# A change to a kernel

A Trainium2 kernel in raw Bass. Each change is traced through the code before it is run; then its result is given, and at the end why.

## The inputs

From the reference program:

~~~python
kernel_name = 'mk_seq_preln_d2_jaxref_r4_7e42b8'
~~~

The reference program's inputs, by name, type and shape:

~~~text
L0_attn_x: float32 [8, 1024, 256]
L0_attn_w_qkv: float32 [256, 768]
L0_attn_w_out: float32 [256, 256]
L0_ffn_proj: float32 [256, 16]
L0_ffn_C1: float32 [16, 128]
L0_ffn_Win1: float32 [257, 128]
L0_ffn_Wout1: float32 [1024, 128]
L0_ffn_C2: float32 [16, 128]
L0_ffn_Win2: float32 [1025, 128]
L0_ffn_Wout2: float32 [256, 128]
L1_attn_Wq_down: float32 [256, 1024]
L1_attn_Wk_down: float32 [256, 1024]
L1_attn_Wv_down: float32 [256, 1024]
L1_attn_Wq_up_c: float32 [64, 8]
L1_attn_Wq_up_e: float32 [64, 8]
L1_attn_Wk_up_c: float32 [64, 8]
L1_attn_Wk_up_e: float32 [64, 8]
L1_attn_Wv_up: float32 [64, 16]
L1_attn_Wc: float32 [256, 256]
L1_ffn_Ws1: float32 [256, 128]
L1_ffn_Ws2: float32 [128, 256]
L1_ffn_W1: float32 [8, 256, 128]
L1_ffn_W2: float32 [8, 128, 256]
L1_ffn_Wr: float32 [256, 8]
~~~

## The kernel

This version passes the check below. Parts that the changes do not touch are left out, as marked.

~~~python
import concourse.bass as bass
from concourse import mybir
from concourse.alu_op_type import AluOpType as ALU
from collections import namedtuple
from contextlib import ExitStack
F32 = mybir.dt.float32
BF16 = mybir.dt.bfloat16
F16 = mybir.dt.float16
I32 = mybir.dt.int32
ACT = mybir.ActivationFunctionType
AX = mybir.AxisListType
P = 128
# ... lines 13 to 49 left out
QRING, SRING = 4, 2
# ... lines 51 to 56 left out
WEIGHT_LOADS = 15
# ... lines 58 to 71 left out
def attention_passes():
    passes = [(0, 0, 0)]
    for b in range(B):
        passes.append((b, 0, 1))
# ... lines 76 to 100 left out
def projection(b, l, c):
    steps = ([] if l else [("after", ("stat", b, c))]) + normalisation(2 * l, b, c) + ([] if b else [("after", ("scb", l))])
    for m in range(2):
        for w in range(2):
            steps += [([("qk_", b, l, c, m, w)], "" if m or w else "+scratch"), ([("qk", b, l, c, m, w)], "")]
    old = values_before(b, l, c)
    if old:
        steps.append(("after", ("pv", UNIT[old[0], old[1], NG - 1, old[2]], TT - 1)))
# ... lines 109 to 111 left out
def splits(b, l, c, w):
    steps = []
    for m in range(2):
        steps.append(("after", ("qk", b, l, c, m, w)))
        steps += [([(kind, b, l, c, m, w)], "") for kind in (("rot", "add", "p0") if l else ()) + ("p2",)]
# ... lines 117 to 122 left out
def divided(u):
# ... lines 124 to 128 left out
    if k >= YT and g == 1:
        steps.append(("after", ("ao", *PASSES[k - YT], TPC // 2 - 1)))
# ... lines 131 to 146 left out
    before = [("after", ("out", n // NC, n % NC))] if n >= 0 else []
    return before + [([("load", b, c)], ""), ([("stat", b, c)], "")]
SETUP_TIME, SETUP_LOADED = 20.0, 20.0
TIMES = {
# ... lines 151 to 154 left out
    "xt": (0.44, ("ACT", 0.6)), "qk_": (0.86,), "qk": (0.86, ("ACT", 1.09)),
    "rot": (0.0, ("DVE", 0.75), ("POOL", 1.25)), "add": (0.0, ("POOL", 2.6)), "p0": (0.0, ("ACT", 0.63)),
# ... lines 157 to 190 left out
def windows():
    out = [([], projection(0, 0, 1), loaded(0, 0) + loaded(0, 1) + scaling(0) + projection(0, 0, 0) + [([("setup",)], "")] + scaling(1), []),
           ([(0, 0, 0)], [], loaded(1, 0) + projection(1, 0, 0), [])]
    for b in range(B):
# ... lines 195 to 199 left out
        if b == 0:
            out.append(([(0, 0, 1)], attended(0, 0, 0) + first_ffn(0, 0), first, []))
            out.append(([(1, 0, 0), (0, 1, 0)], attended(0, 0, 1) + first_ffn(0, 1), second, []))
        elif more:
            out.append(([(b, 0, 1)], attended(b, 0, 0) + first_ffn(b, 0), ahead, attended(b - 1, 1, 0) + second_ffn(b - 1, 0)))
            out.append(([(b - 1, 1, 1)], attended(b, 0, 1) + first_ffn(b, 1), first, []))
            out.append(([(b + 1, 0, 0)] + ([(b, 1, 0)] if b < B - 2 else []), [], second, seconds))
        else:
            out.append(([(b, 0, 1)], attended(b, 0, 0) + first_ffn(b, 0), [], []))
            out.append(([(b - 1, 1, 0), (b - 1, 1, 1)], attended(b, 0, 1) + first_ffn(b, 1), first + second, attended(b - 1, 1, 0) + second_ffn(b - 1, 0)))
            out.append(([(b, 1, 1)], [], [], seconds))
    out.append(([(B - 1, 1, 0)], [], [], attended(B - 1, 1, 1) + second_ffn(B - 1, 1)))
    out.append(([], [], [], attended(B - 1, 1, 0) + second_ffn(B - 1, 0)))
    return out
class Plan:
# ... lines 215 to 225 left out
    def put(self, item, end):
        self.order.append(item)
# ... lines 228 to 276 left out
    def give(self, n):
# ... lines 278 to 281 left out
        for item in items:
# ... lines 283 to 304 left out
            elif item[0] == "hid":
                self.st.append(time)
# ... lines 307 to 309 left out
            if item[0] == "mx":
                self.waiting.append((item[1], time + MARGIN))
# ... lines 312 to 346 left out
    def load_stack(self):
# ... lines 348 to 351 left out
        if start <= self.pe:
            self.order.append(("ld", u))
            self.loads[u] = self.transfer(start, 4, 3.6 if UNITS[u][3] else 2.4)
            self.next_load += 1
    def score(self):
# ... lines 357 to 363 left out
        for b in banks:
            end = self.on("DVE", self.pe + HOP, (0.21 if diagonal and n == 1 else 0.15) + n * width / 960)
            self.ring.append(end)
# ... lines 367 to 372 left out
    def max_rows(self):
# ... lines 374 to 377 left out
        self.ring.append(end)
# ... lines 379 to 390 left out
    def scores_t(self, u, j, h):
# ... lines 392 to 397 left out
        for b in banks:
            end = self.on("ACT", self.pe + HOP, 0.17 + n * (z - a) / 1200)
            self.st.append(end)
# ... lines 401 to 405 left out
        if h == PAIRS - n:
            self.stepped += 1
            self.held.append((u, j))
# ... lines 409 to 414 left out
    def weighing_time(self, u, j):
        b, l, g, c = UNITS[u]
        values = [("v", b, l, j // TPC, tp) for tp in range(TPC // 2)] if g == 0 else []
        if j == key_tiles(c)[-1] and u > 1:
            values.append(("os", u - 2))
# ... lines 420 to 430 left out
    def weigh(self, alone=True):
# ... lines 432 to 436 left out
        self.pvs.append(self.pe + HOP)
# ... lines 438 to 441 left out
def extra_time(item):
    if item[0] == "hid" and item[3] == 0:
        return TABLE
    if item[0] == "qk" and item[2]:
# ... lines 446 to 452 left out
def unit_work(u):
    c = UNITS[u][3]
    return sum(6 * (z - a) / 2400 + 0.2 for a, z in (query_range(j, c) for j in key_tiles(c)))
def score_work(u):
    return sum(2 * (packed(dict(score_parts(i))[p]) * dict(score_parts(i))[p] / 1000 + 0.12) for _, _, i, _, p in score_items(u))
# ... lines 458 to 488 left out
def program_order():
# ... lines 490 to 494 left out
    for u in range(len(UNITS)):
        starts.append(total)
# ... lines 497 to 501 left out
    def size(chain):
        return sum(TIMES[item[0]][0] for step in chain if step[0] != "after" for item in step[0])
# ... lines 504 to 506 left out
    while main or todo or any(plan.chains) or plan.held:
# ... lines 508 to 516 left out
        if begin:
# ... lines 518 to 520 left out
            whole, passed = rule.pace * sum(unit_work(u) for u in units), 0.0
            window_end = position + sum(PAIRS // packed_t(j, UNITS[u][3]) for u in units for j in key_tiles(UNITS[u][3]))
# ... lines 523 to 536 left out
        if pair is not None:
            choices.append((pair, rule.pair, plan.weigh_pair, ()))
        elif time is not None:
            choices.append((time, SINGLE, plan.weigh, ()))
        if plan.waiting:
            choices.append((max(plan.waiting[0][1], plan.ring_time()), MAX_ROWS, plan.max_rows, ()))
        for n in range(SPLITS, OUTPUTS + 1):
            if plan.head(n):
                choices.append((plan.chain_time(n), 9, "wait", ()))
        if plan.may_load(plan.next_load):
            choices.append((max(plan.parts[key] for key in needed(plan.next_load)), 9, "wait", ()))
        for n in range(MAINS):
            time = plan.chain_time(n)
            if time is not None and not takes_time(plan.head(n)):
                choices.append((time, 9, "wait", ()))
            elif time is not None:
                due = not main or given[n] * whole <= passed * sizes[n]
                burst = "gelu" in plan.locks and plan.locks["gelu"] == n
                if time < NEVER:
                    choices.append((time, BURST if burst else rule.due if due else rule.chain, "chain", (n,)))
        time = plan.score_time()
        if time is not None:
            time = max(time, plan.busy["DVE"] - rule.ahead_dve)
            choices.append((time, rule.late if late(plan.s_unit, len(plan.s_items)) > 0 else rule.fed if plan.busy['DVE'] - now < rule.feed_dve else rule.s, plan.score, ()))
        if main and "gelu" not in plan.locks and position < window_end:
            time = plan.scores_t_time(*main[0])
            if time is not None:
                time = max(time, plan.busy["ACT"] - rule.ahead_act)
                choices.append((time, rule.fed_st if plan.busy['ACT'] - now < rule.feed_act else rule.st, "st", main[0]))
# ... lines 566 to 570 left out
        can = [choice for choice in choices if choice[0] <= now + 0.02 and choice[2] != "wait"]
# ... lines 572 to 584 left out
            if j == 0 and h == 0:
                begins[u] = plan.pe
            plan.scores_t(u, j, h)
            position += 1
            c = UNITS[u][3]
            line = starts[u] + DENSE * unit_work(u) * (j * PAIRS + h + packed_t(j, c)) / (PAIRS * len(key_tiles(c)))
            a, z = query_range(j, c)
            passed += 2 * packed_t(j, c) * (1.5 * (z - a) / 2400 + 0.05)
        else:
            what()
        if what != "wait":
            gap = 0.0
    order = plan.order
    last = max(n for n, item in enumerate(order) if item[0] == "gate")
    plan.take(("flag",))
    FINISH.append(plan.pe)
    PLACE.update(plan.place)
    return order[:last + 1] + [("flag",)] + order[last + 1:]
def choice_mode(plan, choice):
    what, args = choice[2], choice[3]
    if what == "chain":
        step = plan.head(args[0])
        kind = step[0][0][0]
    elif what == "st" or what == plan.score:
        kind = "s"
    elif what == plan.max_rows:
        kind = "mt"
    else:
        kind = "pv"
    return MODES.get(kind, "strips")
EARLY = True
PLACE = {}
FINISH = []
ORDER = program_order()
def ordinals(*kinds):
    index = {}
    for item in ORDER:
# ... lines 622 to 627 stand in the diff
ROPE = ordinals("rot")
ADD = ordinals("add")
PART2 = ordinals("p2")
PART0 = {}
for _item in ORDER:
    if _item[0] == "p0" or _item[0] == "qk" and _item[2] == 0:
        PART0[_item[1:]] = len(PART0)
LN = ordinals("rstd")
VAR = {}
for _kind, *_key in ORDER:
    if _kind == "stat":
        VAR[(0, *_key)] = len(VAR)
    elif _kind == "ao" and _key[3] == TPC // 2 - 1:
        VAR[1 + 2 * _key[1], _key[0], _key[2]] = len(VAR)
    elif _kind == "fo" and _key[2] == TPC // 2 - 1:
        VAR[2, _key[0], _key[1]] = len(VAR)
ENT = ordinals("epow")
MT = ordinals("mt")
MOST = ordinals("most")
STORED = ordinals("os")
DIVIDED = ordinals("dv")
KEEP = ordinals("keep")
UP = ordinals("up")
DIAGONAL, COUNTED = {}, 0
for _item in ORDER:
    if _item[0] == "st" and _item[2] // TPC == UNITS[_item[1]][3]:
        COUNTED += 1
        DIAGONAL[_item[1:3]] = COUNTED
def last_transposed(u, j):
    return ("st", u, j, PAIRS - packed_t(j, UNITS[u][3]), 1)
PASS = {key: n for n, key in enumerate(PASSES)}
LAST_UNIT = {key: UNIT[key[0], key[1], NG - 1, key[2]] for key in PASSES}
def plan_transposed():
    before, kept, readers, last = {}, {}, {}, {}
    for item in ORDER:
        kind = item[0]
        if kind == "xt" and item[4] == 0:
# ... lines 665 to 669 left out
        if kind in ("qk", "v"):
            readers["xt", 2 * item[2], item[1], item[3]] = item
        elif kind in ("lg", "h1"):
            readers["xt", 1, item[1], item[2]] = item
        elif kind in ("rt", "up"):
# ... lines 675 to 683 left out
def transformer_kernel(nc, x_d, w_qkv_d, w_out_d, proj_d, c1_d, win1_d, wout1_d, c2_d, win2_d, wout2_d,
# ... lines 685 to 687 left out
    with ctx:
# ... lines 689 to 696 left out
        scratch = sb("scratch", [P, QRING + SRING, BANK])
# ... lines 698 to 758 left out
        qf = [scratch[:, i] for i in range(QRING)]
        qs = [scratch[:, QRING + i] for i in range(SRING)]
# ... lines 761 to 766 left out
        down = flat[:, 0:3 * KD * H * L].rearrange("p (w k n) -> p w k n", w=3, k=KD)
        dT = flat[:, 3 * KD * H * L:].rearrange("p (i d) -> p i d", d=D)
        early = ffn[:, 5:9].rearrange("p a n -> p (a n)")
        wo1_s = early[:, 0:O].rearrange("p (o r) -> p o r", r=R)
        wo2_s = early[:, O:O + KD * R].rearrange("p (o r) -> p o r", r=R)
        up = early[:, O + KD * R:O + KD * R + 3 * 2 * DH].rearrange("p (w n) -> p w n", w=3)
        wT = x[:, X_SLOTS - 1].rearrange("p t d -> p (t d)")[:, 0:2 * D].rearrange("p (a d) -> p a d", a=2)
        q_d = [[nc.dram_tensor(f"q_{b}_{l}", [H, DH, KP, T], F16) for l in range(2)] for b in range(B)]
        k_d = [[nc.dram_tensor(f"k_{b}_{l}", [H, DH, KP, T], F16) for l in range(2)] for b in range(B)]
        o_d = nc.dram_tensor("o", [len(UNITS), P, BANK], F32)
        inverse_d = nc.dram_tensor("inverse_sums", [len(UNITS), P, STRIP], F32)
        kept_d = nc.dram_tensor("kept", [B, NC, P, KD, BANK], F32)
        ps = ctx.enter_context(nc.psum_tensor("ps", [P, 8 * BANK], F32))
        bank = [ps[:, BANK * b:BANK * (b + 1)] for b in range(8)]
        o_bank = bank[O_BANK]
        t_bank = [bank[b] for b in BANKS]
        def sem(name):
            return ctx.enter_context(nc.semaphore(name))
        ready0 = sem("ready0")
        up_zeroed = sem("up_zeroed")
        qkv_loaded = sem("qkv_loaded")
        fold_loaded = sem("fold_loaded")
        w_loaded = sem("w_loaded")
        w_full = sem("w_full")
        w_drained = [sem("w_drained_act"), sem("w_drained_dve")]
        x_loaded = [sem(f"x_loaded{i}") for i in range(X_SLOTS)]
        out_done = [sem(f"out_done{i}") for i in range(X_SLOTS)]
        full = [sem(f"tile_full{i}") for i in range(len(BANKS))]
        drained = [sem(f"tile_drained{i}") for i in range(len(BANKS))]
        ln_var = sem("ln_var")
        ln_root = sem("ln_root")
        ln_rstd = sem("ln_rstd")
        xn_ready = sem("xn_ready")
        halves_swapped = sem("halves_swapped")
        largest_ready = sem("largest_ready")
        factor_ready = sem("factor_ready")
        weights_scaled = sem("weights_scaled")
# ... lines 804 to 810 stand in the diff
        stk_loaded = [sem(f"stk_loaded{i}") for i in range(NBUF)]
        m_loaded = sem("m_loaded")
        most_ready = sem("most_ready")
        mx_ready = sem("mx_ready")
        p_ready = sem("p_ready")
        pv_done = sem("pv_done")
        o_drained = sem("o_drained")
        o_stored = [sem(f"o_stored{i}") for i in range(2)]
        o_loaded = sem("o_loaded")
        inverted = sem("inverted")
        inverse_stored = sem("inverse_stored")
        inverse_loaded = sem("inverse_loaded")
        y_ready = sem("y_ready")
        ent_var = sem("ent_var")
        ent_rstd = sem("ent_rstd")
        delta_ready = sem("delta_ready")
        root_ready = sem("root_ready")
        a_ready = sem("a_ready")
        gap_ready = sem("gap_ready")
        egap_ready = sem("egap_ready")
        relu_ready = sem("relu_ready")
        hq_ready = sem("hq_ready")
        kept = sem("kept")
        flag_ready = sem("flag_ready")
        main_done = sem("main_done")
        dve_chain = sem("dve_chain")
        pool_chain = sem("pool_chain")
        g_loaded = sem("g_loaded")
        g_in = sem("g_in")
        g_up = sem("g_up")
        g_relu = sem("g_relu")
        g_square = sem("g_square")
        g_down = sem("g_down")
        g_add = sem("g_add")
        g_out = sem("g_out")
        def written(eng, key):
            b, n = PLACE[key]
            eng.wait_ge(full[b], n + 1)
        def arrived(eng, key):
            written(eng, key)
            return t_bank[PLACE[key][0]]
        def read_out(key):
            return drained[PLACE[key][0]]
        def in_sbuf(eng, key):
            b, n = PLACE[key]
            eng.wait_ge(drained[b], n + 1)
        def parts_in_dram(eng, o):
            eng.wait_ge(parts_stored[o % PRING], 32 * (o // PRING + 1))
        def tokens(d, b, c):
            return d[b, BANK * c:BANK * (c + 1), :].rearrange("(t p) d -> p t d", p=P)
        g_w1 = stk_k[:].rearrange("p a h t -> p (a h t)").bitcast(F32)[:, 0:NE * KD * FE]\
            .rearrange("p (e k f) -> p e k f", e=NE, k=KD)
        g_w2 = stk_k[:].rearrange("p a h t -> p (a h t)").bitcast(F32)[:, NE * KD * FE:NE * KD * FE + NE * D]\
            .rearrange("p (e d) -> p e d", e=NE)
        ROUTED = [(b, c, e) for b in range(B) for c in range(NC) for e in range(NE)]
        sorted_up = [item[1:] for item in UP]
        block = ctx.enter_context(nc.Block())
        @block.sync
        def _(sp):
            def load_x(b, c):
                n, i = NC * b + c, x_slot(b, c)
                if n >= X_SLOTS:
                    sp.wait_ge(out_done[i], 16 * (n // X_SLOTS))
                elif n == X_SLOTS - 1:
                    sp.wait_ge(w_drained[0], SETUP_COPIES[0])
                    sp.wait_ge(w_drained[1], SETUP_COPIES[1])
                sp.dma_start(x[:, i], tokens(x_d, b, c)).then_inc(x_loaded[i], 16)
            def store_parts(b, l, c, m, w):
                o = PROJ["qk", b, l, c, m, w]
                sp.wait_ge(parts_ready, PART2["p2", b, l, c, m, w] + 1)
                src, stored = parts[:, o % PRING], parts_stored[o % PRING]
                heads, cols = slice(MH * m, MH * (m + 1)), slice(BANK * c, BANK * (c + 1))
                rows = (k_d if w else q_d)[b][l][heads, :, :, cols].rearrange("h d p t -> (h d) p t")
# ... lines 884 to 889 stand in the diff
                b, l, g, c = UNITS[u]
                for k in range(c + 1):
                    for w in range(2):
                        parts_in_dram(sp, PROJ["qk", b, l, k, g // 2, w])
                if u >= NBUF:
                    written(sp, last_transposed(u - NBUF, key_tiles(UNITS[u - NBUF][3])[-1]))
                loaded, i, n = stk_loaded[u % NBUF], u % NBUF, BANK * (c + 1)
                for r in range(2):
                    heads, rows = slice(HG * g + r, HG * (g + 1), 2), slice(HALF * r, HALF * r + ROWS_S)
                    q = q_d[b][l][heads, :, :, BANK * c:BANK * (c + 1)].rearrange("h d p t -> (d p) h t")
                    sp.dma_start(stk_q[rows, i], q).then_inc(loaded, 16)
                    k = k_d[b][l][heads, :, :, 0:n].rearrange("h d p t -> (d p) h t")
                    sp.dma_start(stk_k[rows, i, :, 0:n], k).then_inc(loaded, 16)
            def load_max(u):
                in_sbuf(sp, ("mt", u))
                for r in range(2):
                    rows = slice(HALF * r + ROWS_S, HALF * r + ROWS)
                    sp.dma_start(stk_q[rows, u % NBUF], mT[NP * PAIRS * r:NP * PAIRS * (r + 1)]).then_inc(m_loaded, 16)
            def store_o(u):
                sp.wait_ge(o_drained, u + 1)
                sp.dma_start(o_d[u], oT[:, u % 2]).then_inc(o_stored[u % 2], 16)
            def load_o(u):
                b, l, g, c = UNITS[u]
                k, kd = PASS[b, l, c], g // 2
                for v in (u - 1, u):
                    sp.wait_ge(o_stored[v % 2], 16 * (v // 2 + 1))
                if k >= YT and kd == 0:
                    written(sp, ("ao", *PASSES[k - YT], TPC // 2 - 1))
                if DIVIDED["dv", u]:
                    sp.wait_ge(y_ready, DIVIDED["dv", u])
                strips = o_d[u - 1:u + 1].rearrange("u (h s) n -> (u h) s n", s=STRIP)
                sp.dma_start(yT[:, k % YT, kd], strips[:, 0:DH]).then_inc(o_loaded, 16)
                sp.dma_start(sums[:], strips[:, DH].rearrange("h (a n) -> h a n", n=STRIP)).then_inc(o_loaded, 16)
            def store_inverse(u):
                sp.wait_ge(inverted, DIVIDED["dv", u] + 1)
                sp.dma_start(inverse_d[u], sums[:]).then_inc(inverse_stored, 16)
# ... lines 926 to 929 left out
            def keep(b, c):
                for kd in range(KD):
                    in_sbuf(sp, ("xt", 3, b, c, kd))
                sp.dma_start(kept_d[b, c], turned[:, turned_slot(("xt", 3))]).then_inc(kept, 16)
            def store_x(b, c):
                in_sbuf(sp, ("down", b, c, 1))
# ... lines 936 to 939 left out
            for w, d in enumerate((wqd_d, wkd_d, wvd_d)):
                sp.dma_start(down[:, w], d.rearrange("(k p) n -> p k n", p=P)).then_inc(fold_loaded, 16)
            sp.dma_start(wo1_s, wout1_d.rearrange("(o p) r -> p o r", p=P)).then_inc(fold_loaded, 16)
            sp.dma_start(wo2_s, wout2_d.rearrange("(o p) r -> p o r", p=P)).then_inc(fold_loaded, 16)
            sp.wait_ge(up_zeroed, 1)
            hd = DH // 2
            for odd in range(2):
                part = up[L * odd:L * (odd + 1), :, DH * odd:DH * (odd + 1)]
                sp.dma_start(part[:, 0, 0:hd], wquc_d).then_inc(fold_loaded, 16)
                sp.dma_start(part[:, 0, hd:DH], wque_d).then_inc(fold_loaded, 16)
                sp.dma_start(part[:, 1, 0:hd], wkuc_d).then_inc(fold_loaded, 16)
                sp.dma_start(part[:, 1, hd:DH], wkue_d).then_inc(fold_loaded, 16)
                sp.dma_start(part[:, 2], wvu_d).then_inc(fold_loaded, 16)
            sp.wait_ge(pool_chain, 9)
            for r in range(2):
                here, there = slice(HALF * r, HALF * (r + 1)), slice(HALF * (1 - r), HALF * (2 - r))
                sp.dma_start(ident_x[here], ident_b[there]).then_inc(halves_swapped, 16)
                sp.dma_start(mask_x[here], mask_b[there, BANK - P:BANK]).then_inc(halves_swapped, 16)
            weights = [
                (wo[0][:], w_out_d.rearrange("(k p) n -> p k n", p=P)),
                (projw[:, :, 0:E0], proj_d.rearrange("(k p) n -> p k n", p=P)),
                (c12[0:E0], c1_d), (c12[STRIP:STRIP + E0], c2_d),
                (win1[:], win1_d[0:D, :].rearrange("(k p) r -> p k r", p=P)),
                (bias1[:], win1_d[D:D + 1, :].rearrange("a r -> r a")),
                (win2[:], win2_d[0:O, :].rearrange("(o p) r -> p o r", p=P)),
                (bias2[:], win2_d[O:O + 1, :].rearrange("a r -> r a")),
                (wo[1][:], wc_d.rearrange("(k p) n -> p k n", p=P)),
                (projw[:, :, E0:E0 + NE], wr_d.rearrange("(k p) n -> p k n", p=P)),
                (ws1[:], ws1_d.rearrange("(k p) f -> p k f", p=P)),
                (ws2[:], ws2_d), (cos[:], cos_d), (sin[:], sin_d), (kidx[:], kidx_d),
            ]
            assert len(weights) == WEIGHT_LOADS
            late = [weights]
            def load_weights():
                for dst, src in late[0]:
                    sp.dma_start(dst, src).then_inc(w_loaded, 16)
            for kind, *key in ORDER:
# ... lines 977 to 982 stand in the diff
                    load_stack(*key)
                    if key == [1]:
                        load_weights()
                elif kind == "mt":
                    load_max(*key)
                elif kind == "os":
                    store_o(*key)
                elif kind == "ol":
                    load_o(*key)
                elif kind == "rs":
                    store_inverse(*key)
                elif kind == "rl":
                    load_inverse(*key)
                elif kind == "keep":
                    keep(*key)
                elif kind == "out":
                    store_x(*key)
            for i in range(X_SLOTS):
                n = len([1 for b in range(B) for c in range(NC) if x_slot(b, c) == i])
                sp.wait_ge(out_done[i], 16 * n)
            sp.wait_ge(kept, 16 * NC * B)
            sp.wait_ge(flag_ready, 1)
            routed = sp.value_load(flag_i[:], min_val=0, max_val=1)
            with sp.If(routed > 0):
                sp.wait_ge(main_done, 3)
                sp.dma_start(g_w1, w1_d.rearrange("e (k p) f -> p e k f", p=P)).then_inc(g_loaded, 16)
                sp.dma_start(g_w2, w2_d.rearrange("e p d -> p e d")).then_inc(g_loaded, 16)
                for n in range(NC * B):
                    b, c = n // NC, n % NC
                    sp.dma_start(x[:, 0], tokens(out_d, b, c)).then_inc(g_in, 16)
                    sp.dma_start(turned[:, 0], kept_d[b, c]).then_inc(g_in, 16)
                    sp.wait_ge(g_add, NE * (n + 1))
                    sp.dma_start(tokens(out_d, b, c), x[:, 0]).then_inc(g_out, 16)
                    sp.wait_ge(g_out, 16 * (n + 1))
        @block.tensor
        def _(pe):
            def claim(key):
# ... lines 1020 to 1028 left out
            def need_xT(n, b, c):
                for kd in range(KD):
                    in_sbuf(pe, ("xt", n, b, c, kd))
# ... lines 1032 to 1050 left out
            def project_qk(kd, b, l, c, m, w):
                key = ("qk", b, l, c, m, w)
                if kd == 0:
                    if l not in scaled:
                        scaled.append(l)
# ... lines 1056 to 1104 left out
            first_packed = [item[1:] for item in ORDER if item[0] == "s" and packed(dict(score_parts(item[2]))[item[4]]) > 1]
# ... lines 1106 to 1127 left out
            def weigh_values(u, j):
# ... lines 1129 to 1131 left out
                else:
                    in_sbuf(pe, last_transposed(u, j))
                if j == 0 and u:
                    pe.wait_ge(o_drained, u)
                if g == 0 and j % TPC == 0:
                    for tp in range(TPC // 2):
                        in_sbuf(pe, ("v", b, l, j // TPC, tp))
# ... lines 1139 to 1161 left out
            def by_tokens_again(key, source):
                in_sbuf(pe, source)
# ... lines 1164 to 1171 left out
            def gates(b, c, n):
                in_sbuf(pe, ("at", b, c))
# ... lines 1174 to 1184 left out
            def hidden(b, c, o):
                if o == 0:
                    in_sbuf(pe, ("h1", b, c))
                pt, done = claim(("hid", b, c, o))
                in_strips(pt, wout1T[:, P * o:P * (o + 1)], z1, True, True).then_inc(done, 1)
            def second_product(b, c, k):
                in_sbuf(pe, ("hid", b, c, k))
# ... lines 1192 to 1195 left out
            def last_product(b, c, tp):
                in_sbuf(pe, ("z", b, c))
# ... lines 1198 to 1201 left out
            def expert_down(b, c, tp):
                in_sbuf(pe, ("up", b, c))
# ... lines 1204 to 1257 left out
            for item in ORDER:
# ... lines 1259 to 1265 left out
                elif kind in ("qk_", "qk"):
                    project_qk(kind == "qk", *key)
# ... lines 1268 to 1279 left out
                elif kind in ("ao_", "ao"):
                    pe.wait_ge(w_loaded, 16 * WEIGHT_LOADS)
# ... lines 1282 to 1329 left out
        def _(act):
# ... lines 1331 to 1340 left out
            def normalised(n, b, c, a):
                i, src = NC * n + c, x[:, x_slot(b, c)]
                if a == 0:
# ... lines 1344 to 1347 left out
                    normed.append((n, b, c))
# ... lines 1349 to 1351 left out
            def copy_q(item):
                b, l, c, m, w = item[1:]
                o = PROJ[item]
                if o >= QRING:
                    act.wait_ge(parts_ready, QRING * (o // QRING))
# ... lines 1357 to 1361 left out
                act.activation(qf[o % QRING], pt, ACT.Copy).then_inc(read_out(item), 1)
            def part0(*key):
                o = PROJ["qk", *key]
                if o >= PRING:
                    parts_in_dram(act, o - PRING)
                act.wait_ge(rope_ready, ADD["add", *key] + 1)
                act.activation(parts[:, o % PRING, 0], qf[o % QRING], ACT.Copy).then_inc(part0_ready, 1)
# ... lines 1369 to 1407 left out
            def copy_narrow(item):
                if last_narrow:
                    written(act, last_narrow[-1])
                last_narrow.append(("logit" if item[0] == "lg" else "route", *item[1:]))
# ... lines 1412 to 1437 left out
            for item in ORDER:
# ... lines 1439 to 1443 left out
                elif kind == "qk":
# ... lines 1445 to 1486 left out
        @block.gpsimd
        def _(pool):
            n = 0
            def done(ins):
                nonlocal n
                n += 1
                ins.then_inc(pool_chain, 1)
                pool.wait_ge(pool_chain, n)
            done(pool.memset(ident[:], 0.0))
            done(pool.affine_select(out=ident[:], in_=ident[:], compare_op=ALU.not_equal, fill=1.0, base=0,
                                    pattern=[[-1, P]], channel_multiplier=1))
            pool.sem_inc(ready0, 1)
            done(pool.memset(neg_half[:], -0.5))
            done(pool.memset(half[:], 0.5))
            done(pool.memset(ident_b[:], 0.0))
            done(pool.memset(mask_b[:], 0.0))
            done(pool.affine_select(out=ident_b[:], in_=ident_b[:], compare_op=ALU.not_equal, fill=1.0, base=0,
                                    pattern=[[-1, P]], channel_multiplier=1))
            masks = pool.affine_select(out=mask_b[:, BANK - P:BANK], in_=mask_b[:, BANK - P:BANK], compare_op=ALU.is_ge, fill=NEG, base=0,
                                       pattern=[[-1, P]], channel_multiplier=1)
            done(masks)
            done(pool.tensor_copy(ident_h[:], ident[:]))
            done(pool.memset(stk_k[HALF + 32:P, 0:2, :, :], -2.0 ** MAX_SHIFT))
            pool.sem_inc(ready0, 1)
            def inverse_root(n, b, c):
                i = NC * n + c
                pool.wait_ge(ln_var, VAR[n, b, c] + 1)
                pool.tensor_tensor(rstd[:, i], veps[:, i], neg_half[:], ALU.pow).then_inc(ln_root, 1)
                pool.wait_ge(ln_root, LN["rstd", n, b, c] + 1)
                pool.tensor_tensor(shift[:, i], minus[:, i], rstd[:, i], ALU.mult).then_inc(ln_rstd, 1)
            def in_halves(out, one, two, op):
                for half in range(2):
                    cols = slice(HALF_BANK * half, HALF_BANK * (half + 1))
                    ins = pool.tensor_tensor(out[:, cols], one[:, cols], two[:, cols], op)
                return ins
            def times_cos(*key):
# ... lines 1523 to 1529 stand in the diff
                o = PROJ["qk", *key]
                in_sbuf(pool, ("qk", *key))
                pool.wait_ge(part0_ready, PART0[key] + 1)
                in_halves(parts[:, o % PRING, 1], qf[o % QRING], parts[:, o % PRING, 0], ALU.subtract).then_inc(parts_ready, 1)
            def causal(u, j, h):
                c = UNITS[u][3]
                if j // TPC != c:
                    return
                in_sbuf(pool, ("st", u, j, h, 1))
                k = 2 * packed_t(j, c)
                diag = probs[:, STEP[u, j] % PBUF, 2 * h:2 * h + k, P * j - BANK * c:P * (j + 1) - BANK * c]
                pool.affine_select(out=diag, in_=diag, compare_op=ALU.is_ge, fill=0.0, base=0,
                                   pattern=[[0, k], [1, P]], channel_multiplier=-1).then_inc(p_ready, 1)
            def rotate(*key):
                o, r, w = PROJ["qk", *key], ROPE["rot", *key], key[4]
                in_halves(qs[w], qs[w], sin[:, BANK * key[2]:BANK * (key[2] + 1)], ALU.mult).then_inc(sin_ready, 1)
                pool.wait_ge(cos_ready, r + 1)
                pool.wait_ge(sin_ready, r + 1)
                in_halves(qf[o % QRING], qs[w], qf[o % QRING], ALU.add).then_inc(rope_ready, 1)
            def split_max(u):
                c = UNITS[u][3]
                value = mx[:, u % MXN, :, :, c].rearrange("q (h r) i -> q i r h", r=2)
                if c:
                    pool.wait_ge(most_ready, MOST["most", u] + 1)
                else:
                    in_sbuf(pool, last_scores(u))
                if u:
                    written(pool, ("mt", u - 1))
                done(pool.tensor_scalar(low[:], value, 2.0 ** -MAX_SHIFT, None, ALU.mult))
                done(pool.tensor_copy(mparts[:, :, :, 0, :], low[:]))
                pool.tensor_tensor(mparts[:, :, :, 1, :], low[:], mparts[:, :, :, 0, :], ALU.subtract).then_inc(mx_ready, 1)
            def divide(u):
                b, l, g, c = UNITS[u]
                y = yT[:, PASS[b, l, c] % YT, g // 2]
                pool.wait_ge(o_loaded, 32 * (DIVIDED["dv", u] + 1))
                pool.wait_ge(inverse_loaded, 16 * (DIVIDED["dv", u] + 1))
                in_halves(y, y, inverse, ALU.mult).then_inc(y_ready, 1)
            for kind, *key in ORDER:
                if kind == "rstd":
                    inverse_root(*key)
                elif kind == "dv":
                    divide(*key)
                elif kind == "rot":
                    times_cos(*key)
                elif kind == "add":
                    rotate(*key)
                elif kind == "p2":
                    part2(*key)
                elif kind == "st":
                    causal(*key)
                elif kind == "mx":
                    split_max(*key)
                elif kind == "epow":
                    pool.wait_ge(ent_var, ENT["epow", *key] + 1)
                    pool.tensor_tensor(zsm[:, 2, :], zsm[:, 1, :], neg_half[:], ALU.pow).then_inc(ent_rstd, 1)
                elif kind == "eroot":
                    pool.wait_ge(delta_ready, ENT["epow", *key] + 1)
                    pool.tensor_tensor(zsm[:, 5, :], zsm[:, 4, :], half[:], ALU.pow).then_inc(root_ready, 1)
        @block.vector
        def _(dve):
            links = 0
            def link(ins):
                nonlocal links
                links += 1
                ins.then_inc(dve_chain, 1)
                dve.wait_ge(dve_chain, links)
            def statistics(n, c, src, tiles):
                six = st6[:, (n + 1) // 2]
                for t in tiles:
                    ins = dve.bn_stats(six[:, t, :], src[:, t, :])
                if TPC - 1 not in tiles:
                    return
                link(ins)
                i = NC * n + c
                for t in range(TPC):
                    ins = dve.bn_aggr(mv[:, i, t, :], six[:, t, :])
# ... lines 1606 to 1621 stand in the diff
                    dve.wait_ge(mx_ready, u - MXN + 1)
                width = dict(score_parts(i))[p]
                k = packed(width)
                for r in range(2):
                    heads = slice(2 * h + r, 2 * (h + k), 2)
                    tile, most = arrived(dve, (*item, r))[:, 0:k * width], mx[:, u % MXN, heads, i - TPC * c, p]
                    if BANK * p + width == P * (i + 1) and k == 1:
                        dve.tensor_tensor_reduce(tile, tile, mask_b[:, BANK - width:BANK], 1.0, LOWEST, ALU.add, ALU.max, most)\
                            .then_inc(read_out((*item, r)), 1)
                    else:
                        dve.tensor_reduce(most, tile.rearrange("q (k w) -> q k w", k=k), AX.X, ALU.max)\
                            .then_inc(read_out((*item, r)), 1)
            def greater(u):
                in_sbuf(dve, last_scores(u))
                dve.tensor_tensor(mx[:, u % MXN, :, :, 1], mx[:, u % MXN, :, :, 0], mx[:, u % MXN, :, :, 1], ALU.max).then_inc(most_ready, 1)
            def invert(u):
                dve.wait_ge(o_loaded, 32 * (DIVIDED["dv", u] + 1))
                dve.reciprocal(sums[:], sums[:]).then_inc(inverted, 1)
            def add_to_x(item, b, c, tp):
                pt = arrived(dve, item)
                tiles = x[:, x_slot(b, c), 2 * tp:2 * tp + 2, :]
                dve.tensor_tensor(tiles, pt.rearrange("p (t d) -> p t d", t=2), tiles, ALU.add).then_inc(read_out(item), 1)
            def residual(item, n, b, c, tp):
                add_to_x(item, b, c, tp)
                in_sbuf(dve, item)
                statistics(n, c, x[:, x_slot(b, c)], range(2 * tp, 2 * tp + 2))
            def wide(v):
                return v.rearrange("p (t a) -> p t a", a=1).broadcast_to([P, TPC, E0])
            def every(v):
                return v.rearrange("p (a k) -> p a k", a=1).broadcast_to([P, TPC, E0])
            zs, zq = cum[:, 0, 0:TPC, :], cum[:, 0, TPC:2 * TPC, :]
            mean, square = cum[:, 1, 0:TPC, :], cum[:, 1, TPC:2 * TPC, :]
            one_k, count = every(kidx[:, 1, :]), every(kidx[:, 0, :])
            def centred_logits(item):
                pt = arrived(dve, item)[:, 0:P].rearrange("p (t e) -> p t e", t=TPC)[:, :, 0:E0]
                link(dve.tensor_reduce(zsm[:, 0, :], pt, AX.X, ALU.add))
                link(dve.tensor_scalar(zsm[:, 0, :], zsm[:, 0, :], 1.0 / E0, None, ALU.mult))
                dve.tensor_tensor(zc[:], pt, wide(zsm[:, 0, :]), ALU.subtract).then_inc(read_out(item), 1)
                in_sbuf(dve, item)
                link(dve.tensor_tensor(zt[:], zc[:], zc[:], ALU.mult))
                link(dve.tensor_reduce(zsm[:, 1, :], zt[:], AX.X, ALU.add))
                dve.tensor_scalar(zsm[:, 1, :], zsm[:, 1, :], 1.0 / E0, LN_EPS, ALU.mult, ALU.add).then_inc(ent_var, 1)
            def entmax(b, c, part):
# ... lines 1665 to 1680 left out
                elif part == 3:
                    link(dve.tensor_tensor(zq, zs, zs, ALU.mult))
                    flat = [v.rearrange("p t k -> p (t k)") for v in (going[:], cum[:, 0], cum[:, 2])]
                    link(dve.tensor_tensor_scan(flat[2], flat[0], flat[1], 0.0, ALU.mult, ALU.add))
                elif part == 4:
# ... lines 1686 to 1689 left out
                    link(dve.tensor_tensor(zt[:], zt[:], one_k, ALU.add))
                elif part == 5:
# ... lines 1692 to 1695 left out
                    link(dve.tensor_reduce(zsm[:, 3, :], zw[:], AX.X, ALU.add))
                    link(dve.tensor_tensor(zw[:], count, wide(zsm[:, 3, :]), ALU.is_equal))
                    link(dve.tensor_tensor(zt[:], zw[:], zt[:], ALU.mult))
                    dve.tensor_reduce(zsm[:, 4, :], zt[:], AX.X, ALU.add).then_inc(delta_ready, 1)
                    link(dve.tensor_tensor(zw[:], zw[:], mean, ALU.mult))
                    link(dve.tensor_reduce(zsm[:, 3, :], zw[:], AX.X, ALU.add))
                    link(dve.tensor_tensor(zc[:], zc[:], wide(zsm[:, 3, :]), ALU.subtract))
                else:
                    dve.wait_ge(root_ready, n + 1)
                    link(dve.tensor_tensor(zc[:], zc[:], wide(zsm[:, 5, :]), ALU.add))
                    dve.scalar_tensor_tensor(zu[:, :, 0:E0], zc[:], 0.0, zc[:], ALU.max, ALU.mult)
                    dve.scalar_tensor_tensor(zu[:, :, STRIP:], zc[:], 0.0, zc[:], ALU.max, ALU.mult).then_inc(a_ready, 1)
            def gated(item, bias, gate_item, dst):
                pt = arrived(dve, item)
                in_sbuf(dve, gate_item)
                dve.scalar_tensor_tensor(dst, pt, bias[:, 0:1], gsb[gate_item[3]], ALU.add, ALU.mult).then_inc(read_out(item), 1)
            def router(item):
# ... lines 1713 to 1715 left out
                in_sbuf(dve, item)
# ... lines 1717 to 1720 left out
            def gates(b, c):
                g = gate[:, b, TPC * c:TPC * (c + 1)]
                dve.wait_ge(egap_ready, UP["up", b, c] + 1)
                link(dve.tensor_scalar(zsm[:, 1, :], zsm[:, 1, :], 1.0, None, ALU.add))
# ... lines 1725 to 1774 left out
            def powers(l):
# ... lines 1776 to 1778 left out
                in_sbuf(dve, item)
                link(dve.tensor_scalar(wtop[:], wtop[:], LEAST, None, ALU.max))
                link(dve.tensor_scalar(wbits[:, 0:1], wtop[:].bitcast(I32), BITS, None, ALU.bitwise_and))
                link(dve.tensor_scalar(wbits[:, 1:2], wbits[:, 0:1], -1.0, float(WEIGHT_BITS), ALU.mult, ALU.add))
                link(dve.tensor_scalar(wbits[:, 2:3], wbits[:, 1:2], -1.0, float(INVERSE_BITS), ALU.mult, ALU.add))
                two = wbits[:].bitcast(F32)
                dve.tensor_scalar(wdiag[:, 0:2], ident[0:2, 0:2], two[:, 1:2], None, ALU.mult)
                dve.tensor_scalar(wdiag[:, 2:4], ident[0:2, 0:2], two[:, 2:3], None, ALU.mult).then_inc(factor_ready, 1)
            def scale_weights(l):
                item = ("scb", l)
                dve.tensor_copy(factors[:, l], arrived(dve, item)[:, 0:4]).then_inc(read_out(item), 1)
                in_sbuf(dve, item)
                for w in range(2):
                    cols = wqkv[l][:, :, D * w:D * (w + 1)]
                    dve.tensor_scalar(cols, cols, factors[:, l, w:w + 1], None, ALU.mult)
                dve.scalar_tensor_tensor(unscale[:, l:l + 1], factors[0:1, l, 2:3], SCALE, factors[0:1, l, 3:4], ALU.mult, ALU.mult)\
                    .then_inc(weights_scaled, 1)
            dve.memset(ones[:], 1.0)
            dve.memset(projw[:], 0.0)
            dve.memset(up, 0.0).then_inc(up_zeroed, 1)
            dve.memset(going[:, :, 1:E0], 1.0)
            dve.memset(going[:, :, 0:1], 0.0)
            def fill_constants():
                dve.memset(vaug[:, :, :, :, DH:DH + 1], 1.0)
                dve.memset(stk_k[32:HALF, :, :, :], -2.0 ** MAX_SHIFT)
                dve.memset(stk_k[HALF + 32:P, 2:NBUF, :, :], -2.0 ** MAX_SHIFT)
                dve.memset(o_bank, 0.0)
                dve.wait_ge(pool_chain, 9)
                dve.drain().then_inc(ready0, 1)
            for item in ORDER:
                kind, *key = item
                if kind == "stat":
                    b, c = key
                    dve.wait_ge(x_loaded[x_slot(b, c)], 16 * ((NC * b + c) // X_SLOTS + 1))
                    statistics(0, c, x[:, x_slot(b, c)], range(TPC))
                elif kind == "wm":
                    largest(*key)
                elif kind == "sca":
                    powers(*key)
                elif kind == "scb":
# ... lines 1819 to 1826 stand in the diff
                    maximum(*key)
                elif kind == "most":
                    greater(*key)
                elif kind == "rc":
                    invert(*key)
                elif kind == "ao":
                    b, l, c, tp = key
                    residual(item, 1 + 2 * l, b, c, tp)
                elif kind == "fo":
                    residual(item, 2, *key)
                elif kind == "logit":
                    centred_logits(item)
                elif kind == "ent":
                    entmax(*key)
                elif kind == "h1":
                    gated(item, bias1, ("g", *key, 0), z1)
                elif kind == "z":
                    if key[2] == OC - 1:
                        gated(("z", *key[:2]), bias2, ("g", *key[:2], 1), z2)
                elif kind == "route":
                    router(item)
                elif kind == "gate":
                    gates(*key)
                elif kind == "up":
                    square_relu(item)
                elif kind == "down":
                    add_to_x(item, *key)
                elif kind == "flag":
                    any_routed(item)
            dve.drain().then_inc(main_done, 1)
            dve.wait_ge(flag_ready, 1)
            routed = dve.value_load(flag_i[:], min_val=0, max_val=1)
            with dve.If(routed > 0):
                for q, (b, c, e) in enumerate(ROUTED):
                    dve.wait_ge(g_relu, q + 1)
                    dve.scalar_tensor_tensor(hr[:], bank[2], 0.0, hr[:], ALU.max, ALU.mult).then_inc(g_square, 1)
                    if q:
                        dve.wait_ge(g_add, q)
                    dve.wait_ge(g_down, q + 1)
                    for t in range(TPC):
                        ins = dve.scalar_tensor_tensor(x[:, 0, t, :], bank[t // 2][:, D * (t % 2):D * (t % 2 + 1)],
                                                       gate[:, b, TPC * c + t, e:e + 1], x[:, 0, t, :], ALU.mult, ALU.add)
# ... lines 1869 to 1901 left out
~~~

## The check

Each version is built for the chip and then run in the instruction-level simulator with its race detector on. The run must end, and the outputs must be finite and agree with the reference within bounds. A version can fail by a data race, a semaphore race, a deadlock, NaN or inf, wrong values, a read of memory that it has not written, or a refusal by the build. The simulator fills memory that was never written with NaN and refuses most reads of bytes that still belong to an earlier tile. The race detector takes semaphore waits and drains, with what follows from them, as order. Queue order serves between TensorE's matmuls and transposes, except in the row-tile case below; on another engine it does not order a compute instruction's write after an earlier compute instruction's read, whatever the distance. It also counts as data races, when nothing orders them, two engines on one PSUM bank and 32-partition quadrant, reads included; two matmuls from different row tiles of one tiling mode into one bank and quadrant; and two Pool instructions in which different Q7 cores both read or both write the same 16 partitions, the cores being counted from each operand's start partition. A wait on an engine's compute instruction covers its earlier compute instructions. Most reads of SBUF or PSUM bytes last written under another tensor's name are refused, padding included.

## Change 1, to the kernel above

~~~diff
--- before.py
+++ after.py
@@ -622,6 +622,10 @@
         if item[0] in kinds:
             index[item] = len(index)
     return index
+SWAPS = {}
+for _item in ORDER:
+    if _item[0] == "rot":
+        SWAPS[_item[1:]] = sum(key[4] == _item[5] for key in SWAPS)
 STEP = {key: n for n, key in enumerate(dict.fromkeys(item[1:3] for item in ORDER if item[0] == "st"))}
 PV = ordinals("pv")
 PROJ = ordinals("qk")
@@ -804,7 +808,7 @@
         part0_ready = sem("part0_ready")
         parts_ready = sem("parts_ready")
         parts_stored = [sem(f"parts_stored{i}") for i in range(PRING)]
-        swap_ready = sem("swap_ready")
+        swap_ready = [sem(f"swap_ready{w}") for w in range(2)]
         cos_ready = sem("cos_ready")
         sin_ready = sem("sin_ready")
         rope_ready = sem("rope_ready")
@@ -884,6 +888,15 @@
                 two = src[:, 0:1, :].broadcast_to([P, 2, BANK]) if w else src
                 sp.dma_start(rows[:, 0:2, :], two).then_inc(stored, 16)
                 sp.dma_start(rows[:, 2, :], src[:, w]).then_inc(stored, 16)
+            rotated = [[], []]
+            def swap_pairs(*key):
+                o, w = PROJ["qk", *key], key[4]
+                in_sbuf(sp, ("qk", *key))
+                if rotated[w]:
+                    sp.wait_ge(rope_ready, ADD["add", *rotated[w][-1]] + 1)
+                rotated[w].append(key)
+                for odd in range(2):
+                    sp.dma_start(qs[w][odd:P:2], qf[o % QRING][1 - odd:P:2]).then_inc(swap_ready[w], 16)
             def load_stack(u):
                 if u == 0:
                     sp.wait_ge(ready0, 3)
@@ -977,6 +990,8 @@
                 if kind == "load":
                     if key[0] or key[1] > 1:
                         load_x(*key)
+                elif kind == "rot":
+                    swap_pairs(*key)
                 elif kind == "p2":
                     store_parts(*key)
                 elif kind == "ld":
@@ -1523,7 +1538,7 @@
                 o, r = PROJ["qk", *key], ROPE["rot", *key]
                 if r == 0:
                     pool.wait_ge(w_loaded, 16 * WEIGHT_LOADS)
-                pool.wait_ge(swap_ready, r + 1)
+                pool.wait_ge(swap_ready[key[4]], 32 * (SWAPS[key] + 1))
                 q = qf[o % QRING]
                 in_halves(q, q, cos[:, BANK * key[2]:BANK * (key[2] + 1)], ALU.mult).then_inc(cos_ready, 1)
             def part2(*key):
@@ -1606,16 +1621,6 @@
                 link(ins)
                 dve.tensor_scalar(minus[:, i], mv[:, i, :, 0], -1.0, None, ALU.mult)
                 dve.tensor_scalar(veps[:, i], mv[:, i, :, 1], LN_EPS, None, ALU.add).then_inc(ln_var, 1)
-            rotated = [[], []]
-            def swap_pairs(*key):
-                o, r, w = PROJ["qk", *key], ROPE["rot", *key], key[4]
-                in_sbuf(dve, ("qk", *key))
-                if rotated[w]:
-                    dve.wait_ge(rope_ready, ADD["add", *rotated[w][-1]] + 1)
-                else:
-                    dve.wait_ge(w_loaded, 16 * WEIGHT_LOADS)
-                rotated[w].append(key)
-                dve.stream_shuffle(qs[w], qf[o % QRING], [i ^ 1 for i in range(32)]).then_inc(swap_ready, 1)
             def maximum(u, i, h, p):
                 item, c = ("s", u, i, h, p), UNITS[u][3]
                 if u >= MXN and item == score_items(u)[0]:
@@ -1819,8 +1824,6 @@
                     scale_weights(*key)
                     if key == [0]:
                         fill_constants()
-                elif kind == "rot":
-                    swap_pairs(*key)
                 elif kind == "setup":
                     fold()
                 elif kind == "s":
~~~

### Trace

**1. Hunks in order.**
- `SWAPS`: for each "rot" item, the count of earlier rots with the same `w`.
- `swap_ready` changes from one semaphore to a list of two, indexed by `w`.
- `swap_pairs` is added on SP: waits on the "qk" drain and on `rope_ready`, then two DMAs from `qf[o % QRING]` to `qs[w]`, 16 each on `swap_ready[w]`.
- SP's ORDER loop gains a `rot` branch before `p2`.
- Pool's `times_cos` waits for `32 * (SWAPS[key] + 1)` on `swap_ready[key[4]]`.
- DVE loses `swap_pairs`: `stream_shuffle`, its drain wait, its `rope_ready` wait and a first-trip `w_loaded` wait.
- DVE's loop loses the `rot` branch.

**2. Are keys and counts right?** A rot item is `("rot", b, l, c, m, w)`. Thus `_item[1:]` is the five-tuple `(b,l,c,m,w)` and `_item[5]` is `w`, the same field as `key[4]`. The sum is evaluated before the new key is stored, so the first rot of `w=0` gets 0, the second 1, the third 2. `times_cos(*key)` holds the same five-tuple. Its waits are 32, 64, 96, and so on, for each `w` separately. Each trip adds 16+16 = 32. `SWAPS` stands after `ORDER = program_order()`, so the name exists. The counts match.

**3. Can a later swap fill an earlier wait?** Two DMAs in flight share one semaphore, which the Trainium skill (DMA page) warns about for partial counts. Here the wait demands the full 32 from both. A third DMA on that semaphore belongs to the next rot of the same `w`, issued only after `sp.wait_ge(rope_ready, ADD["add", *rotated[w][-1]] + 1)`. That increment comes from Pool's last add in `rotate`, which Pool runs after its own wait for 32 in `times_cos`. So trip 2's increments follow trip 1's wait. With `w=0` and `w=1` on separate semaphores, a swap of the other half cannot help either count.

**4. Values and coverage.** `odd=0` writes partitions 0,2,…,126 of `qs[w]` from 1,3,…,127. `odd=1` writes 1,3,…,127 from 0,2,…,126. Hence `qs[p] = qf[p^1]`, which is what `[i ^ 1 for i in range(32)]` gave in each 32-partition block. Both DMAs together write all 128 rows before Pool reads, so nothing unwritten remains. Source and destination are slices of `scratch`, so there is no cast and no change of tensor name.

**5. Is an operand stepping two partitions legal?** The exact-one-row rule in the SBUF page of the Trainium skill is for compute engines. For DMAs the stated fault is a partition step in a later dim; here the step of two rows is dim 0, and the last dim is one contiguous row of BANK elements. Sides are 64 by BANK each, and SBUF to SBUF is already used for `ident_x`. Per DMA there are 64 rows, far below the descriptor limit. No stated rule is broken, although a non-unit partition step on an SBUF tile in a DMA has no second example in the printed lines.

**6. Read of qf.** The writer is ACT's `act.activation(qf[o % QRING], pt, ACT.Copy).then_inc(read_out(item), 1)`. SP waits `in_sbuf(sp, ("qk", *key))` on that very increment. The next writer is Pool's in-place cos product, after the full 32, so after both DMAs ended. Reuse of the slot by `copy_q` waits on `parts_ready`, which comes later still through `part2`. Every access is ordered.

**7. Write of qs.** Trip 1 for each `w`: slots 4 and 5 may have had setup users in left-out lines. A layer-1 qk depends on x after the layer-0 residuals on DVE and on PE and ACT work since setup, so the DVE and ACT work before that in the queues is covered by those waits. Trip 2: Pool wrote `qs[w]` with the sin product and read it in the add. `in_halves` increments on its second half only, and a wait on it covers the earlier instructions. SP's wait on `rope_ready` therefore closes both write-after-read and write-after-write. Middle and last trips repeat this pattern.

**8. Does DVE lose an order it needed?** The removed `w_loaded` wait could have protected `kidx`, `bias1` and `bias2`. Rots exist only for `l` nonzero (`if l` in `splits`), and `first_ffn(0, 0)` with its entmax precedes layer 1 of that chunk, so the removed wait could not have been the one covering those first reads. They are reached through PE: "ao" starts with `pe.wait_ge(w_loaded, 16 * WEIGHT_LOADS)`, and DVE's `arrived` on logit or h1 results follows that PE work. The constants cos and sin are read by Pool, which keeps its own `w_loaded` wait at `r == 0`.

The removed drain and rope waits might also have carried reuse of DVE buffers such as `veps`. A next-batch `fo` result comes from PE after the earlier layer-1 qk product; that product needs the transposed normalised x, which needed Pool's `rstd` work. This chain does not pass through rot.

**9. Can SP now block itself?** The weights are issued by SP at `if key == [1]`. Pool's first rot waits for them, and SP's second rot of a `w` waits for that Pool work. If two such rots preceded `("ld", 1)`, SP would hang. The window list puts pass (0,0,0), whose units include unit 1, in its second window together with only `loaded(1, 0)` and a layer-0 projection. Layer 1 needs the first FFN, which needs that attention. So ld 1 comes first.

**10. Other cycles through SP.** SP, Pool, ACT and PE walk the same ORDER. A rot on SP waits for the qk drain and for the previous add of that `w`. `splits` lists rot, add, p0, p2 for m=0 before rot for m=1, so the awaited add stands earlier. Pool's work before that add waits on earlier items: o loads, score drains and, through PE's scores, stack loads issued by SP beforehand. SP's `p2` store waits on Pool's p2, whose rot swap SP has already issued. Waits point backwards, so SP may be delayed, but no printed line closes a ring. Exact placement of "rl" against "dv" lies in left-out lines; nothing printed shows it inverted.

**11. Weighing.** Counts, coverage and both hazards on `qs` and `qf` close. The riskiest new access is the DMA write into `qs[w]` on its reuse; the `rope_ready` wait on SP closes it. What remains is the partition step of two in the DMA operands and the unseen placement of some SP items. The forecast is that the version will pass.

Verdict before the run: it passes the check (chance of passing: 86 in 100).

### Result

The version passed the check.

## Why change 1 passed

A near version failed with a semaphore race:

~~~text
SemaphoreRace: Pool (I-41733) waits for semaphore $145 swap_ready >= 32, which can be met by SP (I-320) (incremented it to 16), SP (I-321) (incremented it to 32) and also by SP (I-327) (incremented it to 48), SP (I-328) (incremented it to 64): on hardware the wait may pass after either.
~~~

From that version to this one:

~~~diff
--- before.py
+++ after.py
@@ -623,4 +623,8 @@
             index[item] = len(index)
     return index
+SWAPS = {}
+for _item in ORDER:
+    if _item[0] == "rot":
+        SWAPS[_item[1:]] = sum(key[4] == _item[5] for key in SWAPS)
 STEP = {key: n for n, key in enumerate(dict.fromkeys(item[1:3] for item in ORDER if item[0] == "st"))}
 PV = ordinals("pv")
@@ -805,5 +809,5 @@
         parts_ready = sem("parts_ready")
         parts_stored = [sem(f"parts_stored{i}") for i in range(PRING)]
-        swap_ready = sem("swap_ready")
+        swap_ready = [sem(f"swap_ready{w}") for w in range(2)]
         cos_ready = sem("cos_ready")
         sin_ready = sem("sin_ready")
@@ -893,5 +897,5 @@
                 rotated[w].append(key)
                 for odd in range(2):
-                    sp.dma_start(qs[w][odd:P:2], qf[o % QRING][1 - odd:P:2]).then_inc(swap_ready, 16)
+                    sp.dma_start(qs[w][odd:P:2], qf[o % QRING][1 - odd:P:2]).then_inc(swap_ready[w], 16)
             def load_stack(u):
                 if u == 0:
@@ -1535,5 +1539,5 @@
                 if r == 0:
                     pool.wait_ge(w_loaded, 16 * WEIGHT_LOADS)
-                pool.wait_ge(swap_ready, 32 * (r + 1))
+                pool.wait_ge(swap_ready[key[4]], 32 * (SWAPS[key] + 1))
                 q = qf[o % QRING]
                 in_halves(q, q, cos[:, BANK * key[2]:BANK * (key[2] + 1)], ALU.mult).then_inc(cos_ready, 1)
~~~

The likeliest break is the count on `swap_ready`. The stream shuffle was one increment; the swap is now two DMAs of 16 each, and beyond the swap's own "qk" drain `swap_pairs` on SP holds a swap back only by `rotated[w]`, the previous rotation of the same `w`. The first rotation of the other `w` has no such wait.

On one shared semaphore, SP can therefore have two pairs in flight. The near version shows it: Pool's wait for 32 can be met by I-320 and I-321 (16, 32) and also by I-327 and I-328 (48, 64). The message names no `w`, but the latter are the other `w`'s pair: a second pair of the same `w` would wait on `rope_ready`, which Pool raises only after this very wait. The message supplies the deciding rule, and the DMA page agrees: a later DMA's early completions can fill an earlier one's count, so where a wait counts only one in-flight slot's increments and another slot's are ordered neither after that wait nor after those it counts, each slot needs its own semaphore.

Here `swap_ready` is a list of two, each DMA increments `swap_ready[w]`, and Pool waits for `32 * (SWAPS[key] + 1)`, counted per `w`. The next pair on that semaphore waits for `rope_ready` from the previous add. Pool issues that add only after its own swap wait, so no later increment can meet an earlier wait. The same `rope_ready` wait protects reuse of `qs[w]`.

The trace in hindsight. Step 3 decided it: separate semaphores per `w`, and a third DMA on one of them held behind `rope_ready`. The near version's message confirms that this was the live risk.

The run settles step 5's doubt, a step of two partitions in a DMA operand, for the build and the simulator only; on a chip it is not run. It also shows that no SP ring closes under this order.

Step 9 rested on left-out lines for "whose units include unit 1". Step 10 proved "the awaited add stands earlier" only inside one `splits` chain; the interleaving of chains is not printed. Steps 7 and 8 guessed at setup users of slots 4 and 5 and at reuse of `veps`.

To carry over. When one engine instruction becomes several DMAs on a semaphore, check whether the issuer can start another buffer's DMAs with increments ordered neither after the consumer's wait nor after the increments that it counts. If it can, look for a semaphore and a count per buffer, with reuse held behind the consumer.
